# A change to a kernel

A Trainium2 kernel in raw Bass. Each change is traced through the code before it is run; then its result is given, and at the end why.

## The inputs

From the reference program:

~~~python
kernel_name = 'mk_perceiver_d1_seqx_r2_e72c59'
~~~

The reference program's inputs, by name, type and shape:

~~~text
x: float32 [8, 64, 512]
ctx_1024: float32 [8, 1601, 512]
L0_xattn_Wq1: float32 [16, 512, 32]
L0_xattn_Wk1: float32 [16, 512, 32]
L0_xattn_Wv1: float32 [16, 512, 32]
L0_xattn_bv1: float32 [16, 32]
L0_xattn_Wq2: float32 [16, 512, 32]
L0_xattn_Wk2: float32 [16, 512, 32]
L0_xattn_Wv2: float32 [16, 512, 32]
L0_xattn_bv2: float32 [16, 32]
L0_xattn_g1: float32 [512]
L0_xattn_be1: float32 [512]
L0_xattn_g2: float32 [512]
L0_xattn_be2: float32 [512]
L0_xattn_g3: float32 [512]
L0_xattn_be3: float32 [512]
L0_xattn_Wf1: float32 [512, 2048]
L0_xattn_bf1: float32 [2048]
L0_xattn_Wf2: float32 [2048, 512]
L0_xattn_bf2: float32 [512]
L0_attn_Wq: float32 [512, 512]
L0_attn_Wk: float32 [512, 512]
L0_attn_Wv: float32 [512, 512]
L0_attn_conv_q: float32 [512, 4]
L0_attn_conv_k: float32 [512, 4]
L0_attn_conv_v: float32 [512, 4]
L0_attn_Wb: float32 [512, 4]
L0_attn_Wdec: float32 [512, 4]
L0_attn_Wmix: float32 [512, 4]
L0_attn_conv_mix: float32 [4, 4]
L0_attn_mix_bias: float32 [4]
L0_attn_rms_w: float32 [128]
L0_attn_Wo: float32 [512, 512]
L0_ffn_Wg: float32 [512, 8]
L0_ffn_bg: float32 [8]
L0_ffn_W1: float32 [8, 512, 2048]
L0_ffn_W2: float32 [8, 512, 2048]
L0_ffn_W3: float32 [8, 2048, 512]
~~~

## The kernel

This version passes the check below. Parts that the changes do not touch are left out, as marked.

~~~python
from contextlib import ExitStack
import numpy as np
import concourse.bass as bass
import concourse.mybir as mybir
F32 = mybir.dt.float32
F32R = mybir.dt.float32r
U32 = mybir.dt.uint32
ALU = mybir.AluOpType
ACT = mybir.ActivationFunctionType
AX = mybir.AxisListType
P = 128
B, S, D = 8, 64, 512
TOK = B * S
NT = TOK // P
NC = D // P
H, E = 16, 32
NP = H // 2
SCALE = float(E) ** -0.5
CTX = 1601
CW = CTX + 1
G = 256
EPS = 1e-5
MASKED = -3.0e38
HID = 2048
NH = HID // P
GH = 4
NEXP = 8
CAP = int(TOK / NEXP * 1.25)
TAPS = 4
def build(nc, a, out):
    ctx = ExitStack()
    sems = {}
    def sem(name):
        if name not in sems:
            sems[name] = ctx.enter_context(nc.semaphore(name))
        return sems[name]
    base = 2176
    def at(name, offset, shape, dt=F32):
        return nc.alloc_sbuf_tensor_at(name, shape, dt, offset=base + offset)
    sc = ctx.enter_context(nc.psum_tensor("sc", [P, 4, 512], F32))
# ... lines 41 to 43 left out
    bank = [sc[:, 0, :], sc[:, 1, :], sc[:, 2, :], sc[:, 3, :], ring[0][:, :], ring[1][:, :], turnbank[:, :], pv[:, :]]
    ident = at("ident", 0, [P, P])
# ... lines 46 to 50 left out
    nmax = at("nmax", 1536, [P, 2, NP])
    esum = at("esum", 1600, [P, 2, NP])
    rinv = at("rinv", 1664, [P, 2, NP])
    cat = at("cat", 2048, [P, D])
    xa = at("xa", 4096, [P, NT, D])
    R = 12288
    qT = at("qT", R, [P, NC, TOK])
    prob = at("prob", R + 8192, [P, 4, 512])
    wk_h = at("wk_h", R + 16384, [P, NC, D], F32R)
    wk_l = at("wk_l", R + 24576, [P, NC, D], F32R)
    wv_h = at("wv_h", R + 32768, [P, NC, D], F32R)
    wv_l = at("wv_l", R + 40960, [P, NC, D], F32R)
# ... lines 63 to 71 left out
    bv2 = at("bv2", R + 208960, [P, D])
    mix = at("mix", R + 211008, [P, D])
    nm = at("nm", R + 213056, [P, 2, 2, H])
    psum = at("psum", R + 213312, [P, 2, 2, H])
    corr = at("corr", R + 213568, [P, 2, H])
# ... lines 77 to 100 stand in the diff
        return a[name].rearrange("(c p) n -> p c n", p=P)
    def row_dram(name):
        return a[name].partition_broadcast(P)
    block = ctx.enter_context(nc.Block())
    class Chain:
        def __init__(self, eng, name):
            self.eng, self.sem, self.n = eng, sem(name), 0
        def __call__(self, instruction):
            self.n += 1
            instruction.then_inc(self.sem, 1)
            self.eng.wait_ge(self.sem, self.n)
    def over_tiles(v, n=NT):
        return v.unsqueeze(1).to_broadcast([v.shape[0], n, v.shape[1]])
    def over_width(v, w):
        return v.unsqueeze(2).to_broadcast([v.shape[0], v.shape[1], w])
# ... lines 116 to 124 left out
    def norm_apply(dve, n, dst, src, t):
        dve.wait_ge(sem("rstd_ready"), norm_count(n, t))
        return dve.tensor_scalar(dst[:, t, :], src[:, t, :], mv[:, t, 0:1], rstd[:, t:t + 1], ALU.subtract, ALU.mult)
    def norm_center(dve, src, t, gain):
        return dve.scalar_tensor_tensor(src[:, t, :], src[:, t, :], mv[:, t, 0:1], gain, ALU.subtract, ALU.mult)
    def norm_shift(dve, n, dst, src, t, shift):
        dve.wait_ge(sem("rstd_ready"), norm_count(n, t))
        return dve.scalar_tensor_tensor(dst[:, t, :], src[:, t, :], rstd[:, t:t + 1], shift, ALU.mult, ALU.add)
    def norm_affine(dve, link, n, dst, src, t, gain, shift):
        dve.wait_ge(sem("variance_ready"), norm_count(n, t))
        link(norm_center(dve, src, t, gain))
        return norm_shift(dve, n, dst, src, t, shift)
    def sp_self(sp):
# ... lines 138 to 148 stand in the diff
                           pattern=[[-1, P]], channel_multiplier=1).then_inc(sem("ident_ready"), 1)
# ... lines 150 to 165 stand in the diff
        for t in range(NT):
            norm_apply(dve, 0, xa, xin, t).then_inc(sem("normed"), 1)
# ... lines 168 to 289 stand in the diff
            pe.wait_ge(sem("normed"), t + 1)
            for c in range(NC):
                m = pe.transpose(bank[c][:, t * P:(t + 1) * P], xa[:, t, c * P:(c + 1) * P], ident[:, :])
        m.then_inc(sem("turned"), 1)
        pe.wait_ge(sem("turned_copied"), 4)
        for i, b0 in enumerate((0, 4)):
            pe.wait_ge(sem(f"matrix{i}_loaded"), 16)
            for j in range(NC):
# ... lines 298 to 359 stand in the diff
    WIDTHS = (W0, W1)
    FIRST = (0, 512 - W1)
    TILES = (((0, P), (P, P), (2 * P, P)), ((0, P), (P, P), (2 * P, P), (3 * P, W1 - W0)))
    GROUPS = ((0, W0), (W0, W0), (2 * W0, W0), (3 * W0 - 1, W1 + 1))
    NR = 8 * B
# ... lines 365 to 373 left out
    LOADS, JOBS, SEGMENTS = [], [], []
# ... lines 375 to 390 left out
    segment(B - 1, (0, 1), 0, ALL, range(8 * B - 16, 8 * B - 8))
    segment(B - 1, (2,), 1, FAR, range(8 * B - 8, 8 * B - 5))
    segment(B - 1, (3,), 1, NEAR, range(8 * B - 5, 8 * B - 3))
    NX, NJ = len(LOADS), len(JOBS)
    LAST_JOB = [max(k for k in range(NJ) if JOBS[k][1] == x) for x in range(NX)]
    PLAN = [[[] for _ in range(4)] for _ in range(NR)]
    def slots_of(n):
        return 3 if n % 2 else 4
    for first_, last_, rounds_ in SEGMENTS[1:]:
        slots = [(n, s) for n in rounds_ for s in range(slots_of(n))]
# ... lines 401 to 406 stand in the diff
    def value_job(b, c, r):
        return max(k for k in range(NJ) if JOBS[k][0] == "v" and JOBS[k][2] == b
                   and VTILES[JOBS[k][3]][0] == r and JOBS[k][4] in (None, c // 2))
    OWNERS = (("v", "v", "a"), ("v", "a", "v", "a"))
    TURNS = [(n, k) for n in range(NR) for k in range(len(OWNERS[n % 2]))]
# ... lines 412 to 421 left out
    def heads(n):
        c = n % 8 // 2
        return slice(4 * c, 4 * c + 4)
    def score_columns(r):
        return slice(FIRST[r], FIRST[r] + WIDTHS[r])
    X_B = [16 * t + 19 for t in range(NT - 1)]
    def sp_cross(sp):
# ... lines 429 to 435 stand in the diff
                         a["ctxT"][b, :, t0:t0 + w].rearrange("(c p) t -> p c t", p=P)).then_inc(sem(f"ctx_loaded{x % 3}"), 16)
            if x == 4:
                sp.wait_ge(sem("outputs_done"), B)
                for i, name in enumerate(("g2", "be2")):
                    sp.dma_start(rows2[:, i, :], row_dram(name)).then_inc(sem("rows2_loaded"), 16)
    def act_split(act, x):
        w = GROUPS[LOADS[x][1]][1]
        act.wait_ge(sem(f"ctx_loaded{x % 3}"), 16 * (x // 3 + 1))
        if x >= 2:
            act.wait_ge(sem("job_done"), LAST_JOB[x - 2] + 1)
        act.copy(x_h[x % 2][:, :, 0:w], raw[x % 3][:, :, 0:w]).then_inc(sem("ctx_high"), 1)
    def pool_split(pool, x):
        w = GROUPS[LOADS[x][1]][1]
        pool.wait_ge(sem("ctx_high"), x + 1)
# ... lines 450 to 456 stand in the diff
                for k in PLAN[n][s]:
                    if k in LAST_JOB and JOBS[k][1] + 2 < NX:
                        pool_split(pool, JOBS[k][1] + 2)
            if n in X_B:
# ... lines 461 to 465 left out
    def pe_project(pe, k):
        job = JOBS[k]
        x = job[1]
        t0, w = GROUPS[LOADS[x][1]]
        if k >= 2:
            pe.wait_ge(sem("job_copied_v" if k % 2 else "job_copied_a"), k // 2)
        pe.wait_ge(sem("ctx_low"), x + 1)
        if job[0] == "k":
            e = job[3] * P
            for c in range(NC):
                for n, (wt, xt) in enumerate(((wk_h, x_h[x % 2]), (wk_h, x_l[x % 3]), (wk_l, x_h[x % 2]))):
                    m = pe.matmul(ring[k % 2][:, 0:w], wt[:, c, e:e + P], xt[:, c, 0:w],
                                  start=c == 0 and n == 0, stop=c == NC - 1 and n == 2)
        else:
            i, half = job[3], job[4]
            r, j, t = VTILES[i]
            cols = slice(0, D) if half is None else slice(half * G, half * G + G)
            t1 = BASES[r][j] + TILES[r][t][0] - t0
            rows = tile_width(i)
            for c in range(NC):
                for n, (xt, wt) in enumerate(((x_h[x % 2], wv_h), (x_h[x % 2], wv_l), (x_l[x % 3], wv_h))):
                    m = pe.matmul(ring[k % 2][0:rows, 0:cols.stop - cols.start], xt[:, c, t1:t1 + rows], wt[:, c, cols],
                                  start=c == 0 and n == 0, stop=c == NC - 1 and n == 2)
        m.then_inc(sem("job_done"), 1)
    def pe_scores(pe, n):
        b, c, r = n // 8, n % 8 // 2, n % 2
        pe_copied(pe, key_job(b, c, r))
        if n == 0:
            pe.wait_ge(sem("pad_masked"), 1)
            pe.wait_ge(sem("qT_ready"), NC)
        else:
            pe.wait_ge(sem("prob_ready"), 4 * n)
        for j in (0, 1):
            w = W0 if j else WIDTHS[r]
            for i in range(4):
                rows = slice(E * i, E * i + E)
# ... lines 502 to 518 left out
    def pe_outputs(pe, n):
# ... lines 520 to 526 left out
        for j in (0, 1):
            count = len(tiles) - r * j
            for t in range(count):
                i = tile_index(r, j, t)
                rows = tile_width(i)
                for h in range(4):
                    q = (2 * r + j) * S
                    m = pe.matmul(pv[E * h:E * h + E, q:q + S], v[b % 2][0:rows, i, (4 * c + h) * E:(4 * c + h + 1) * E],
                                  pT[0:rows, h * len(tiles) + t, j * S:j * S + S], start=t == 0, stop=t == count - 1)
        m.then_inc(sem("outputs_done"), 1)
    def pe_fold(pe, g):
        pe.wait_ge(sem("outputs_copied"), g + 1)
        for r in (0, 1):
            for j in (0, 1):
                m = pe.matmul(pv[S * j:S * j + S, 2 * P + r * P:3 * P + r * P], part[:, g % 2, (2 * r + j) * S:(2 * r + j + 1) * S],
# ... lines 542 to 551 stand in the diff
            for k in range(max(LAST_JOB[0] + 2, LAST_JOB[x - 1] + 1), LAST_JOB[x] + 1):
                pe_project(pe, k)
            if x >= 2:
                pe_turn_probs(pe, 0, x - 2)
# ... lines 556 to 577 left out
    def job_views(k):
# ... lines 579 to 584 left out
        i, half = job[3], job[4]
        cols = slice(0, D) if half is None else slice(half * G, half * G + G)
        rows = tile_width(i)
        return v[b % 2][0:rows, i, cols], ring[k % 2][0:rows, 0:cols.stop - cols.start]
    def turned_views(n, k):
        rows = block_rows(n)
        return pT[0:rows, 4 * k:4 * k + 4, :].rearrange("p t w -> p (t w)"), turnbank[0:rows, :]
    def act_jobs(act, jobs):
        for k in jobs:
            if k % 2 == 0:
                act.wait_ge(sem("job_done"), k + 1)
                dst, src = job_views(k)
                act.copy(dst, src).then_inc(sem("job_copied_a"), 1)
            if k in LAST_JOB and JOBS[k][1] + 2 < NX:
                act_split(act, JOBS[k][1] + 2)
    def act_turned(act, n, k):
        if turn_owner(n, k) == "a":
            act.wait_ge(sem("tiles_turned"), turn_index(n, k) + 1)
            dst, src = turned_views(n, k)
            act.copy(dst, src).then_inc(sem("turned_a"), 1)
    def act_exp(act, n, i):
# ... lines 606 to 611 left out
        act.activation(prob[:, i, 0:WIDTHS[r]], sc[:, i, score_columns(r)], ACT.Exp, bias=nm[:, b % 2, r, h:h + 1],
                       accum_out=psum[:, b % 2, r, h:h + 1]).then_inc(sem("prob_ready"), 1)
    def act_correction(act, g):
        b, c = g // 4, g % 4
        act.wait_ge(sem("shift_ready"), g + 1)
        act.activation(corr[:, b % 2, 4 * c:4 * c + 4], shift[:, b % 2, 4 * c:4 * c + 4], ACT.Exp)\
           .then_inc(sem("corr_ready"), 1)
    def act_part(act, g):
        act.wait_ge(sem("outputs_done"), B + 2 * g + 2)
        act.copy(part[:, g % 2, :], pv[:, 0:2 * P]).then_inc(sem("outputs_copied"), 1)
    def act_join(act, b):
# ... lines 623 to 631 stand in the diff
                act_jobs(act, jobs[:3])
                act_exp(act, 0, 0)
                act_exp(act, 0, 1)
                act_jobs(act, jobs[3:5])
                act_exp(act, 0, 2)
                act_exp(act, 0, 3)
                act_jobs(act, jobs[5:])
# ... lines 639 to 664 left out
    def dve_jobs(dve, jobs):
        for k in jobs:
            if k % 2:
                dve.wait_ge(sem("job_done"), k + 1)
                dst, src = job_views(k)
                dve.tensor_copy(dst, src).then_inc(sem("job_copied_v"), 1)
    def dve_turned(dve, n, k):
        if turn_owner(n, k) == "v":
            dve.wait_ge(sem("tiles_turned"), turn_index(n, k) + 1)
            dst, src = turned_views(n, k)
            dve.tensor_copy(dst, src).then_inc(sem("turned_v"), 1)
# ... lines 676 to 692 left out
    def dve_mix(dve, link, g):
# ... lines 694 to 703 left out
        dve.tensor_tensor(mixed, folded[:, 1, :, :], mixed, ALU.add).then_inc(sem("group_mixed"), 1)
# ... lines 705 to 707 left out
    def dve_join_shift(dve, link, b):
# ... lines 709 to 711 left out
        dve.tensor_tensor(jf[:, 1, :], jf[:, 2, :], own, ALU.subtract).then_inc(sem("join_shift"), 1)
    def dve_join_factors(dve, link, b):
# ... lines 714 to 717 left out
        link(dve.reciprocal(jf[:, 2, :], jf[:, 1, :]))
        link(dve.tensor_tensor(jf[:, 0, :], jf[:, 0, :], jf[:, 2, :], ALU.mult))
    def dve_join_scale(dve, link, b):
        mixed = mix[:, :].rearrange("p (h e) -> p h e", h=H)
        dve.wait_ge(sem("group_mixed"), 4 * (b + 1))
        link(dve.tensor_tensor(mixed, mixed, over_width(jf[:, 0, :], E), ALU.mult))
    def dve_join_add(dve, link, b):
        k, t = b % 2, b // 2
        r, o = slice(k * S, k * S + S), slice(S - k * S, P - k * S)
        link(dve.tensor_copy(cat[r, :], mix[o, :]))
# ... lines 728 to 737 stand in the diff
                dve_jobs(dve, jobs[:1])
                dve_max(dve, link, 0)
                dve_jobs(dve, jobs[1:])
            if x >= 2:
# ... lines 742 to 795 left out
    def sp_ffn(sp):
        sp.wait_ge(sem("job_done"), NJ)
        sp.dma_start(wf1[:, :, :], w_dram("wf1")).then_inc(sem("matrix0_loaded"), 16)
        sp.dma_start(wf2[:, :, :], w_dram("wf2")).then_inc(sem("matrix1_loaded"), 16)
        sp.wait_ge(sem("outputs_done"), B + NR)
        sp.dma_start(bf2[:, :], row_dram("bf2")).then_inc(sem("rows_loaded"), 16)
        sp.dma_start(bf1[:, :], a["bf1"]).then_inc(sem("rows_loaded"), 16)
        for i, name in enumerate(("g3", "be3")):
            sp.dma_start(rows3[:, i, :], row_dram(name)).then_inc(sem("rows_loaded"), 16)
        sp.dma_start(xres[:, :, :], x_dram).then_inc(sem("x_loaded"), 16)
    def pe_turn(pe, src, n):
        for t in range(NT):
            pe.wait_ge(sem("normed"), NT * n + t + 1)
# ... lines 809 to 811 left out
    def copy_turned(eng, copy, n, chunks, dst):
        eng.wait_ge(sem("turned"), n + 1)
        for c in chunks:
            copy(dst[:, c, :], bank[c]).then_inc(sem("turned_copied"), 1)
# ... lines 816 to 833 left out
    def dve_x_b_end(dve, t):
        norm_shift(dve, 2, xa, xa, t, rows2[:, 1, :]).then_inc(sem("normed"), 1)
    def dve_ffn(dve, link):
        def split(k):
            full, hi, lo = split_views(*SPLITS[k])
            dve.wait_ge(sem("split_high"), 2 + (k + 1 if k < 2 else NC + k + 1))
            dve.tensor_tensor(lo, full, hi.bitcast(F32), ALU.subtract).then_inc(sem("split_low"), 1)
# ... lines 841 to 844 left out
        for c in range(NC):
            dve.wait_ge(sem("split_high"), 2 + 2 + c + 1)
            dve.tensor_tensor(xb_l[:, c, :], bank[c], xb_h[:, c, :].bitcast(F32), ALU.subtract)\
               .then_inc(sem("turned_copied"), 1)
        dve_xor(dve, link)
        dve.wait_ge(sem("rows_loaded"), 64 + 64)
        dve.wait_ge(sem("normed"), 2 * NT + NT)
# ... lines 852 to 861 left out
        for t in range(NT + 1):
# ... lines 863 to 866 left out
            if t >= 1:
                norm_apply(dve, 4, tmp, xa, t - 1).then_inc(sem("normed"), 1)
    def act_ffn(act):
        act.wait_ge(sem("matrix0_loaded"), 32)
        act.wait_ge(sem("round_scored"), NR)
        for what, m in SPLITS:
            full, hi, lo = split_views(what, m)
            if what == "second" and m == 0:
                act.wait_ge(sem("turned"), 3)
                for c in range(NC):
                    act.copy(xb_h[:, c, :], bank[c]).then_inc(sem("split_high"), 1)
                act.wait_ge(sem("rows_loaded"), 64 + 64)
                act.wait_ge(sem("matrix1_loaded"), 32)
            if what == "hidden":
                act.wait_ge(sem("hid_done"), m + 1)
                if m >= 2:
                    act.wait_ge(sem("split_low"), 2 + SPLITS.index(("hidden", m - 2)) + 1)
                    act.wait_ge(sem("down_products"), m - 1)
                act.activation(full, bank[m % 4], ACT.Relu, bias=bf1[:, m:m + 1])
                act.activation(hi, bank[m % 4], ACT.Relu, bias=bf1[:, m:m + 1]).then_inc(sem("split_high"), 1)
            else:
                if m >= 2:
                    act.wait_ge(sem("hid_done" if what == "first" else "down_products"), m - 1)
                act.copy(hi, full).then_inc(sem("split_high"), 1)
    def pe_ffn(pe):
        pe_turn(pe, xa, 2)
        pe.wait_ge(sem("turned_copied"), 12)
        def hidden(m):
            pe.wait_ge(sem("split_low"), 2 + SPLITS.index(("first", m)) + 1)
# ... lines 896 to 900 left out
        def down(m):
            pe.wait_ge(sem("split_low"), 2 + SPLITS.index(("second", m)) + 1)
            pe.wait_ge(sem("split_low"), 2 + SPLITS.index(("hidden", m)) + 1)
# ... lines 904 to 960 left out
    def sp_delta(sp):
        sp.wait_ge(sem("normed"), 3 * NT)
        for i, name in enumerate(("dwk", "dwq", "dwv")):
            sp.dma_start(dw[i][:, :, :], w_dram(name)).then_inc(sem("dw_loaded"), 16)
        for i, name in enumerate(("conv_k", "conv_q", "conv_v")):
            sp.dma_start(conv[:, i, :, :], a[name]).then_inc(sem("delta_small_loaded"), 16)
        sp.dma_start(wgates[:, :, :], w_dram("wgates")).then_inc(sem("delta_small_loaded"), 16)
# ... lines 968 to 970 left out
        sp.dma_start(wg[:, :, :], w_dram("wg")).then_inc(sem("delta_small_loaded"), 16)
        sp.dma_start(bg[:, :], row_dram("bg")).then_inc(sem("delta_small_loaded"), 16)
        sp.dma_start(dwo[:, :, :], w_dram("dwo")).then_inc(sem("dw_loaded"), 16)
    def pool_masks(pool, link):
        pool.wait_ge(sem("outputs_done"), B + NP * B)
        link(pool.iota(zint[:, 0, :], pattern=[[0, P]], base=0, channel_multiplier=1))
        pool.iota(zint[:, 1, :], pattern=[[1, P]], base=0, channel_multiplier=0).then_inc(sem("indices_ready"), 1)
        pool.wait_ge(sem("xor_ready"), 1)
        link(pool.affine_select(out=Z[:, 0, :], in_=Z[:, 0, :], compare_op=ALU.is_gt, fill=0.0, base=0,
                                pattern=[[-1, P]], channel_multiplier=1))
        link(pool.affine_select(out=Z[:, 1, :], in_=Z[:, 1, :], compare_op=ALU.is_gt, fill=0.0, base=0,
                                pattern=[[1, P]], channel_multiplier=-1))
# ... lines 983 to 994 left out
        pool.affine_select(out=sel[:, :, :], in_=sel[:, :, :], compare_op=ALU.not_equal, fill=1.0, base=0,
                           pattern=[[-1, GH], [0, P]], channel_multiplier=1).then_inc(sem("masks_ready"), 1)
# ... lines 997 to 1037 left out
    def dve_delta(dve, link):
# ... lines 1039 to 1041 left out
        for i, g in enumerate((beta, gamma)):
            dve.wait_ge(sem("gate_tanh"), i + 1)
            dve.tensor_scalar(g[:, :], g[:, :], 0.5, 0.5, ALU.mult, ALU.add).then_inc(sem("gates_ready"), 1)
# ... lines 1045 to 1055 left out
        dve.scalar_tensor_tensor(mixr[:, :], trow[:, :], 1.0, mixr[:, :], ALU.add, ALU.mult).then_inc(sem("mix_silu"), 1)
        dve.wait_ge(sem("mix_tanh"), 2)
        dve.tensor_scalar(mixr[:, :], trow[:, :], 0.5, 0.5, ALU.mult, ALU.add).then_inc(sem("gates_ready"), 1)
# ... lines 1059 to 1062 left out
        def dst(n):
# ... lines 1064 to 1107 left out
        for t in range(NT):
            dve.wait_ge(sem("n_ready"), t + 1)
            link(dve.tensor_tensor(four3(xm, t), four3(nT_s, t), over_tiles(mask1[:, :], 4), ALU.mult))
            dve.tensor_tensor(four3(xm, t), over_tiles(ident[:, :], 4), four3(xm, t), ALU.subtract).then_inc(sem("xm_started"), 1)
            dve.wait_ge(sem("nT_ready"), t + 1)
            link(dve.tensor_tensor(four3(xmT, t), four3(nT_all, t), over_tiles(masks[:, 0, :], 4), ALU.mult))
            dve.tensor_tensor(four3(xmT, t), over_tiles(ident[:, :], 4), four3(xmT, t), ALU.subtract).then_inc(sem("xm_started"), 1)
        for t in range(NT):
            dve.wait_ge(sem("qk_done"), t + 1)
            dve.tensor_tensor(four3(qk, t), bank3(turn_bank[t]), over_tiles(incl[:, :], 4), ALU.mult).then_inc(sem("qk_ready"), 1)
# ... lines 1118 to 1125 left out
        for l in range(1, len(LEVELS) - 1):
            for t in range(NT):
                n = NT * (l - 1) + t
                if l < len(LEVELS) - 2:
                    dve.wait_ge(sem("w_done"), n + 1)
                    dve.tensor_tensor(four(xm, t), four(xm, t), bank[4 + t % 2], ALU.subtract).then_inc(sem("xm_ready"), 1)
                dve.wait_ge(sem("wT_done"), n + 1)
                dve.tensor_tensor(four(xmT, t), four(xmT, t), bank[6 + t % 2], ALU.subtract).then_inc(sem("xmT_ready"), 1)
# ... lines 1134 to 1140 left out
        for t in range(NT):
            dve.wait_ge(sem("r2_done"), t + 1)
            dve.tensor_tensor(four(rbuf, t), four(rbuf, t), bank[t], ALU.subtract).then_inc(sem("u_ready"), 1)
# ... lines 1144 to 1151 left out
        for t in range(NT + 1):
            if t < NT:
# ... lines 1154 to 1156 left out
                dve.tensor_scalar(of_tile, of_tile, 1.0 / P, EPS, ALU.mult, ALU.add).then_inc(sem("mean_square"), 1)
# ... lines 1158 to 1161 left out
        for c in (0, 1):
            dve.wait_ge(sem("turned"), 5)
            dve.tensor_scalar(kf[:, c, :], bank[c], rmsw[:, 0:1], None, ALU.mult).then_inc(sem("turned_copied"), 1)
        for t in range(NT):
# ... lines 1166 to 1168 left out
            norm_apply(dve, 5, n2, xa, t).then_inc(sem("normed"), 1)
# ... lines 1170 to 1214 left out
            act.activation(kf[:, c, :], bank[c], ACT.Copy, scale=rmsw[:, 0:1]).then_inc(sem("turned_copied"), 1)
    def pe_delta(pe):
        pe_turn(pe, tmp, 3)
        pe.wait_ge(sem("turned_copied"), 16)
# ... lines 1219 to 1334 left out
        pe.wait_ge(sem("turned_copied"), 20)
# ... lines 1336 to 1341 left out
    FB = HID // D
# ... lines 1343 to 1403 left out
        eng.wait_ge(sem("split_high"), 2 + len(SPLITS) + NC + i + 1)
        return eng.tensor_tensor(w_lo[n % NSLOT][:, :, :], w_raw[n % NSLOT][:, :, :], w_hi[i % 4][:, :, :].bitcast(F32),
                                 ALU.subtract)
    def pool_experts(pool, link):
        pool.wait_ge(sem("turned"), 5)
        link(pool.memset(upper[:, :], 1.0))
        link(pool.affine_select(out=upper[:, :], in_=upper[:, :], compare_op=ALU.is_ge, fill=0.0, base=0,
                                pattern=[[1, P]], channel_multiplier=-1))
# ... lines 1412 to 1419 left out
            piece_low(dve, i).then_inc(sem("split_low"), 1)
# ... lines 1421 to 1499 left out
    def pe_experts(pe):
        pe_turn(pe, n2, 4)
        pe.wait_ge(sem("turned_copied"), 24)
# ... lines 1503 to 1516 left out
        half = NEXP // 2
# ... lines 1518 to 1527 left out
            pe.wait_ge(sem("split_low"), 2 + len(SPLITS) + i + 1)
# ... lines 1529 to 1627 left out
            act.copy(w_hi[i % 4][:, :, :], w_raw[n % NSLOT][:, :, :]).then_inc(sem("split_high"), 1)
    def act_experts(act):
        for t in range(NT):
            act.wait_ge(sem("normed"), 4 * NT + t + 1)
# ... lines 1632 to 1645 left out
        def turned_high(s):
            act.wait_ge(sem("h_turned"), s + 1)
            f = slice(4 * (s % FB), 4 * (s % FB) + 4)
            dst = hT_f[:, :, :] if s % FB == FB - 1 else hT_h[:, f, :]
# ... lines 1650 to 1685 left out
        link = Chain(pool, "pool_chain")
# ... lines 1687 to 1694 left out
        link = Chain(dve, "dve_chain")
# ... lines 1696 to 1748 left out
~~~

## The check

Each version is built for the chip and then run in the instruction-level simulator with its race detector on. The run must end, and the outputs must be finite and agree with the reference within bounds. A version can fail by a data race, a semaphore race, a deadlock, NaN or inf, wrong values, a read of memory that it has not written, or a refusal by the build. The simulator fills memory that was never written with NaN and refuses most reads of bytes that still belong to an earlier tile.

## Change 1, to the kernel above

~~~diff
--- before.py
+++ after.py
@@ -77,24 +77,24 @@
     shift = at("shift", R + 213696, [P, 2, H])
     den = at("den", R + 213824, [P, 2, H])
     jf = at("jf", R + 213952, [P, 3, H])
-    K0 = R + 80064
-    xin = at("xin", K0, [P, NT, D])
-    nT = at("nT", K0 + 8192, [P, NC, TOK])
-    w_in = [at(f"w_in{i}", K0 + 16384 + 8192 * i, [P, NC, D]) for i in range(3)]
-    kT1 = at("kT1", K0 + 40960, [P, NC, TOK])
-    v1 = at("v1", K0 + 49152, [P, NT, D])
-    s1 = at("s1", K0 + 57344, [P, 2, 512])
-    p1 = at("p1", K0 + 61440, [P, 2, 512])
-    pT1 = at("pT1", K0 + 65536, [P, 1024])
-    mask = at("mask", K0 + 69632, [P, S])
-    bv1 = at("bv1", K0 + 69888, [P, D])
-    g1 = at("g1", K0 + 71936, [P, D])
-    be1 = at("be1", K0 + 73984, [P, D])
-    wq2 = at("wq2", K0 + 76032, [P, NC, D])
-    wk2 = at("wk2", K0 + 84224, [P, NC, D])
-    wv2 = at("wv2", K0 + 92416, [P, NC, D])
-    sa = at("sa", K0 + 100608, [P, NT, D])
-    qb1 = at("qb1", R + 8192, [P, B, NP, P])
+    qT1 = at("qT1", R, [P, NC, TOK])
+    kT1 = at("kT1", R + 8192, [P, NC, TOK])
+    bv1 = at("bv1", R + 73728, [P, D])
+    g1 = at("g1", R + 75776, [P, D])
+    be1 = at("be1", R + 77824, [P, D])
+    mask = at("mask", R + 79872, [P, NC, S])
+    w_in = [at(f"w_in{i}", R + 90112 + 8192 * i, [P, NC, D]) for i in range(3)]
+    nT = at("nT", R + 115744, [P, NC, TOK])
+    sa = at("sa", R + 123936, [P, NT, D])
+    p1 = at("p1", R + 132128, [P, 2, 1024])
+    xin = at("xin", R + 145472, [P, NT, D])
+    wk2 = at("wk2", R + 153664, [P, NC, D])
+    wv2 = at("wv2", R + 161856, [P, NC, D])
+    v1 = at("v1", R + 172096, [P, NT, H, E + 1])
+    v1s = at("v1s", R + 180544, [P, NT, H, E + 1])
+    s1 = at("s1", R + 188992, [P, 1024])
+    pT1 = at("pT1", R + 193088, [P, 1024])
+    wq2 = at("wq2", R + 198720, [P, NC, D])
     x_dram = a["x"].rearrange("b s d -> (b s) d").rearrange("(t p) d -> p t d", p=P)
     out_dram = out.rearrange("b s d -> (b s) d").rearrange("(t p) d -> p t d", p=P)
     def w_dram(name):
@@ -138,11 +138,10 @@
         sp.dma_start(xin[:, :, :], x_dram).then_inc(sem("x_loaded"), 16)
         for i, name in enumerate(("wq1", "wk1", "wv1")):
             sp.dma_start(w_in[i][:, :, :], w_dram(name)).then_inc(sem(f"matrix{i}_loaded"), 16)
-        for dst, name in ((bv1, "bv1"), (g1, "g1"), (be1, "be1")):
+        for dst, name in ((bv1, "bv1"), (g1, "g1"), (be1, "be1"), (bv2, "bv2")):
             sp.dma_start(dst[:, :], row_dram(name)).then_inc(sem("rows_loaded"), 16)
-        sp.dma_start(bv2[:, :], row_dram("bv2")).then_inc(sem("rows_loaded"), 16)
-        for dst, name in ((wq2, "wq2"), (wk2, "wk2"), (wv2, "wv2")):
-            sp.dma_start(dst[:, :, :], w_dram(name)).then_inc(sem("w2_loaded"), 16)
+        sp.dma_start(wk2[:, :, :], w_dram("wk2")).then_inc(sem("wk2_loaded"), 16)
+        sp.dma_start(wv2[:, :, :], w_dram("wv2")).then_inc(sem("wv2_loaded"), 16)
     def pool_self(pool, link):
         link(pool.memset(ident[:, :], 0.0))
         pool.affine_select(out=ident[:, :], in_=ident[:, :], compare_op=ALU.not_equal, fill=1.0, base=0,
@@ -150,16 +149,26 @@
         link(pool.memset(mhalf[:, :], -0.5))
         for t in range(NT):
             norm_rstd(pool, link, 0, t)
-        link(pool.memset(mask[:, :], 0.0))
+        link(pool.memset(mask[:, :, :], 0.0))
         for i, half in enumerate((slice(0, S), slice(S, P))):
-            pool.affine_select(out=mask[half, :], in_=mask[half, :], compare_op=ALU.is_ge, fill=MASKED, base=0,
-                               pattern=[[-1, S]], channel_multiplier=1).then_inc(sem("mask_ready"), 1)
+            pool.affine_select(out=mask[half, :, :], in_=mask[half, :, :], compare_op=ALU.is_ge, fill=MASKED, base=0,
+                               pattern=[[0, NC], [-1, S]], channel_multiplier=1).then_inc(sem("mask_ready"), 1)
             pool.wait_ge(sem("mask_ready"), i + 1)
+        for i, v_ in enumerate((v1, v1s)):
+            pool.memset(v_[:, :, :, E:E + 1], 1.0).then_inc(sem("ones_ready"), 1)
+            pool.wait_ge(sem("ones_ready"), i + 1)
         link(pool.memset(ones[:, :], 1.0))
+        pool_split(pool, 0)
+        pool_split(pool, 1)
         for t in range(NT):
             norm_rstd(pool, link, 1, t)
+    def values_copies(eng, copy, t):
+        eng.wait_ge(sem("self_proj_done"), 2 * NC + t + 1)
+        for dst, to, of in ((v1, 0, 0), (v1s, 0, S), (v1s, S, 0)):
+            n = P if dst is v1 else S
+            copy(dst[to:to + n, t, :, 0:E], bank[4 + t][of:of + n, :].rearrange("p (h e) -> p h e", h=H))\
+                .then_inc(sem("v1_copied"), 1)
     def dve_self(dve, link):
-        dve.memset(qb1[:, 0:B // 2, :, :], 0.0).then_inc(sem("qb1_zeroed"), 1)
         dve.wait_ge(sem("x_loaded"), 16)
         for t in range(NT):
             norm_stats(dve, link, xin, t)
@@ -168,122 +177,98 @@
         for c in (0, 1):
             dve.wait_ge(sem("turned"), 1)
             dve.tensor_copy(nT[:, c, :], bank[c]).then_inc(sem("turned_copied"), 1)
-        dve.memset(qb1[:, B // 2:B, :, :], 0.0).then_inc(sem("qb1_zeroed"), 1)
-        dve.wait_ge(sem("qb1_zeroed"), 2)
-        for c in range(NC):
+        dve.wait_ge(sem("rows_loaded"), 64)
+        dve.wait_ge(sem("normed"), NT)
+        link(dve.tensor_tensor(xa[:, :, :], xa[:, :, :], over_tiles(bv1[:, :]), ALU.add))
+        for c in (0, 1):
             dve.wait_ge(sem("self_proj_done"), c + 1)
-            for g in (0, 1):
-                dve.tensor_scalar(qb1[32 * g:32 * g + 32, :, 2 * c + g // 2, (g % 2) * S:(g % 2) * S + S],
-                                  bank[c][32 * g:32 * g + 32, :].rearrange("p (b s) -> p b s", b=B),
-                                  SCALE, None, ALU.mult).then_inc(sem("qb1_filled_v"), 1)
+            dve.tensor_scalar(qT1[:, c, :], bank[c], SCALE, None, ALU.mult).then_inc(sem("self_qk_copied"), 1)
+        dve.wait_ge(sem("split_high"), 1)
+        dve.tensor_tensor(wk_l[:, :, :], wk2[:, :, :], wk_h[:, :, :].bitcast(F32), ALU.subtract).then_inc(sem("split_low"), 1)
         for c in (0, 1):
             dve.wait_ge(sem("self_proj_done"), NC + c + 1)
-            dve.tensor_copy(kT1[:, c, :], bank[4 + c]).then_inc(sem("self_kv_copied"), 1)
-        for t in (0, 1):
-            dve.wait_ge(sem("self_proj_done"), 2 * NC + t + 1)
-            dve.tensor_copy(v1[:, t, :], bank[t]).then_inc(sem("self_kv_copied"), 1)
-        def score_rows(b):
-            return s1[:, b % 2, :].rearrange("p (h t) -> p h t", h=NP)
-        def maxima(b):
-            k, rows = b % 2, score_rows(b)
-            dve.wait_ge(sem("scores_done"), b + 1)
-            if b >= 2:
-                dve.wait_ge(sem("p1_ready"), b - 1)
-            link(dve.tensor_tensor(rows, bank[k].rearrange("p (h t) -> p h t", h=NP), over_tiles(mask[:, :], NP), ALU.add))
-            link(dve.tensor_reduce(nmax[:, k, :], rows, AX.X, ALU.max, negate=True))
-        def take_maxima(b):
-            dve.tensor_tensor(score_rows(b), score_rows(b), over_width(nmax[:, b % 2, :], S), ALU.add)\
-               .then_inc(sem("s1_ready"), 1)
-        def copy_turned_probs(b):
-            r = slice((b % 2) * S, (b % 2) * S + S)
-            dve.wait_ge(sem("probs_turned"), b + 1)
-            dve.tensor_copy(pT1[r, 0:512], bank[2 + 2 * (b % 2)][0:S, :]).then_inc(sem("probs_copied_v"), 1)
-        def rest(b):
-            k, r = b % 2, slice((b % 2) * S, (b % 2) * S + S)
-            dve.wait_ge(sem("p1_ready"), b + 1)
-            link(dve.tensor_reduce(esum[:, k, :], p1[:, k, :].rearrange("p (h t) -> p h t", h=NP), AX.X, ALU.add))
-            link(dve.reciprocal(rinv[:, k, :], esum[:, k, :]))
-            dve.wait_ge(sem("outputs_done"), b + 1)
-            for odd in (0, 1):
-                q = slice(odd * S, odd * S + S)
-                dve.tensor_tensor(sa[r, b // 2, :].rearrange("p (n h e) -> p n h e", n=NP, h=2)[:, :, odd, :],
-                                  bank[6 + k][q, :].rearrange("p (n h e) -> p n h e", n=NP, h=2)[:, :, odd, :],
-                                  over_width(rinv[q, k, :], E), ALU.mult).then_inc(sem("sa_written"), 1)
-        dve.wait_ge(sem("mask_ready"), 2)
-        for b in (0, 1):
-            maxima(b)
-            take_maxima(b)
-        for t in range(NT):
-            copy_turned_probs(2 * t)
-            copy_turned_probs(2 * t + 1)
-            for b in (2 * t + 2, 2 * t + 3):
-                if b < B:
-                    maxima(b)
-                    take_maxima(b)
-            rest(2 * t)
-            rest(2 * t + 1)
-            dve.wait_ge(sem("sa_written"), 4 * (t + 1))
-            if t == 0:
-                dve.wait_ge(sem("rows_loaded"), 64)
-                dve.wait_ge(sem("normed"), NT)
-            link(dve.tensor_tensor(sa[:, t, :], sa[:, t, :], bv1[:, :], ALU.add))
+            dve.tensor_copy(kT1[:, c, :], bank[4 + c]).then_inc(sem("self_qk_copied"), 1)
+        nmax16 = nmax[:, :, :].rearrange("p a b -> p (a b)")
+        def shifted(t):
+            dve.wait_ge(sem("scores_done"), t + 1)
+            if t > 0:
+                dve.wait_ge(sem("p1_ready"), t)
+            else:
+                dve.wait_ge(sem("mask_ready"), 2)
+            dve.tensor_tensor(s1[:, :].rearrange("p (i k) -> p i k", i=4), sc[:, :, 0:G],
+                              over_tiles(mask[:, :, :].rearrange("p c k -> p (c k)"), 4), ALU.add).then_inc(sem("s1_masked"), 1)
+            dve.wait_ge(sem("s1_masked"), t + 1)
+            link(dve.tensor_reduce(nmax16, s1[:, :].rearrange("p (h k) -> p h k", h=H), AX.X, ALU.max, negate=True))
+            dve.tensor_tensor(s1[:, :].rearrange("p (h k) -> p h k", h=H), s1[:, :].rearrange("p (h k) -> p h k", h=H),
+                              over_width(nmax16, S), ALU.add).then_inc(sem("s1_ready"), 1)
+        shifted(0)
+        dve.wait_ge(sem("split_high"), 2)
+        dve.tensor_tensor(wv_l[:, :, :], wv2[:, :, :], wv_h[:, :, :].bitcast(F32), ALU.subtract).then_inc(sem("split_low"), 1)
+        values_copies(dve, dve.tensor_copy, 0)
+        shifted(1)
+        values_copies(dve, dve.tensor_copy, 2)
+        def normalised(t):
+            dve.wait_ge(sem("outputs_done"), 2 * (t + 1))
+            for q in (0, 1):
+                out = bank[6 + q][:, 0:8 * (E + 1)].rearrange("p (m e) -> p m e", e=E + 1)
+                link(dve.reciprocal(rinv[:, q, :], out[:, :, E]))
+                dve.tensor_tensor(sa[:, t, :].rearrange("p (m q n) -> p m q n", m=2, q=2)[:, :, q, :].rearrange("p m (i e) -> p m i e", i=4),
+                                  out[:, :, 0:E].rearrange("p (m i) e -> p m i e", m=2),
+                                  rinv[:, q, :].rearrange("p (m i) -> p m i", m=2).unsqueeze(3).to_broadcast([P, 2, 4, E]),
+                                  ALU.mult).then_inc(sem("sa_written"), 1)
+            dve.wait_ge(sem("sa_written"), 2 * (t + 1))
             link(dve.tensor_tensor(sa[:, t, :], sa[:, t, :], xa[:, t, :], ALU.add))
             norm_stats(dve, link, sa, t)
             norm_affine(dve, link, 1, xa, sa, t, g1[:, :], be1[:, :]).then_inc(sem("normed"), 1)
+        for t in range(NT):
+            if t + 2 < NT:
+                shifted(t + 2)
+            normalised(t)
+        dve_jobs(dve, EARLY)
         for c in (0, 1):
             dve.wait_ge(sem("turned"), 2)
             dve.tensor_copy(nT[:, c, :], bank[c]).then_inc(sem("turned_copied"), 1)
-        dve.wait_ge(sem("split_high"), 1)
-        dve.tensor_tensor(wk_l[:, :, :], wk2[:, :, :], wk_h[:, :, :].bitcast(F32), ALU.subtract).then_inc(sem("split_low"), 1)
-        dve.wait_ge(sem("split_high"), 2)
-        dve.tensor_tensor(wv_l[:, :, :], wv2[:, :, :], wv_h[:, :, :].bitcast(F32), ALU.subtract).then_inc(sem("split_low"), 1)
     def act_self(act):
         for c in (2, 3):
             act.wait_ge(sem("turned"), 1)
             act.copy(nT[:, c, :], bank[c]).then_inc(sem("turned_copied"), 1)
-        act.wait_ge(sem("qb1_zeroed"), 2)
-        for c in range(NC):
+        for c in (2, 3):
             act.wait_ge(sem("self_proj_done"), c + 1)
-            for g in (2, 3):
-                act.mul(qb1[32 * g:32 * g + 32, :, 2 * c + g // 2, (g % 2) * S:(g % 2) * S + S],
-                        bank[c][32 * g:32 * g + 32, :].rearrange("p (b s) -> p b s", b=B),
-                        SCALE).then_inc(sem("qb1_filled_a"), 1)
+            act.mul(qT1[:, c, :], bank[c], SCALE).then_inc(sem("self_qk_copied"), 1)
+        act.wait_ge(sem("wk2_loaded"), 16)
+        act.copy(wk_h[:, :, :], wk2[:, :, :]).then_inc(sem("split_high"), 1)
         for c in (2, 3):
             act.wait_ge(sem("self_proj_done"), NC + c + 1)
-            act.copy(kT1[:, c, :], bank[4 + c]).then_inc(sem("self_kv_copied"), 1)
-        for t in (2, 3):
-            act.wait_ge(sem("self_proj_done"), 2 * NC + t + 1)
-            act.copy(v1[:, t, :], bank[t]).then_inc(sem("self_kv_copied"), 1)
-        def exponentials(b):
-            k = b % 2
-            act.wait_ge(sem("s1_ready"), b + 1)
-            if b >= 2:
-                act.wait_ge(sem("probs_turned"), b - 1)
-                act.wait_ge(sem("sa_written"), 2 * (b - 1))
-            act.activation(p1[:, k, :], s1[:, k, :], ACT.Exp).then_inc(sem("p1_ready"), 1)
-        def copy_turned_probs(b):
-            r = slice((b % 2) * S, (b % 2) * S + S)
-            act.wait_ge(sem("probs_turned"), b + 1)
-            act.copy(pT1[r, 512:1024], bank[3 + 2 * (b % 2)][0:S, :]).then_inc(sem("probs_copied_a"), 1)
+            act.copy(kT1[:, c, :], bank[4 + c]).then_inc(sem("self_qk_copied"), 1)
+        def exponentials(t):
+            act.wait_ge(sem("s1_ready"), t + 1)
+            if t >= 2:
+                act.wait_ge(sem("probs_turned"), t - 1)
+            act.activation(p1[:, t % 2, :], s1[:, :], ACT.Exp).then_inc(sem("p1_ready"), 1)
+        act.wait_ge(sem("wv2_loaded"), 16)
+        act.copy(wv_h[:, :, :], wv2[:, :, :]).then_inc(sem("split_high"), 1)
         exponentials(0)
+        values_copies(act, act.copy, 1)
         exponentials(1)
-        for t in range(NT):
-            copy_turned_probs(2 * t)
-            copy_turned_probs(2 * t + 1)
-            for b in (2 * t + 2, 2 * t + 3):
-                if b < B:
-                    exponentials(b)
+        act_split(act, 0)
+        values_copies(act, act.copy, 3)
+        act_split(act, 1)
+        for t in range(NT):
+            act.wait_ge(sem("probs_turned"), t + 1)
+            if t >= 1:
+                act.wait_ge(sem("outputs_done"), 2 * t)
+            for q in (0, 1):
+                act.copy(pT1[:, q * 512:(q + 1) * 512], bank[4 + q]).then_inc(sem("probs_copied"), 1)
+            if t + 2 < NT:
+                exponentials(t + 2)
+        act_jobs(act, EARLY[:1])
         for c in (2, 3):
             act.wait_ge(sem("turned"), 2)
             act.copy(nT[:, c, :], bank[c]).then_inc(sem("turned_copied"), 1)
-        act.wait_ge(sem("outputs_done"), B)
-        act.wait_ge(sem("w2_loaded"), 48)
-        act.copy(wk_h[:, :, :], wk2[:, :, :]).then_inc(sem("split_high"), 1)
-        act.copy(wv_h[:, :, :], wv2[:, :, :]).then_inc(sem("split_high"), 1)
-        act_split(act, 0)
+        act_jobs(act, EARLY[1:])
         for c in range(NC):
             act.wait_ge(sem("self_proj_done"), 2 * NC + NT + c + 1)
-            act.mul(qT[:, c, :], bank[4 + c], SCALE).then_inc(sem("qT_ready"), 1)
+            act.mul(qT[:, c, :], bank[c], SCALE).then_inc(sem("qT_ready"), 1)
     def pe_self(pe):
         pe.wait_ge(sem("ident_ready"), 1)
         for t in range(NT):
@@ -298,62 +283,73 @@
                 for c in range(NC):
                     m = pe.matmul(bank[b0 + j], w_in[i][:, c, j * P:(j + 1) * P], nT[:, c, :], start=c == 0, stop=c == NC - 1)
                 m.then_inc(sem("self_proj_done"), 1)
+        def scores(t):
+            if t > 0:
+                pe.wait_ge(sem("s1_masked"), t)
+            for c in range(NC):
+                for j in (0, 1):
+                    for i in range(4):
+                        rows, b = slice(E * i, E * i + E), 2 * t + j
+                        m = pe.matmul(sc[S * j:S * j + S, i, c * S:(c + 1) * S], qT1[rows, c, b * S:(b + 1) * S],
+                                      kT1[rows, c, b * S:(b + 1) * S], start=True, stop=True)
+            m.then_inc(sem("scores_done"), 1)
+        def values(t):
+            for c in range(NC):
+                m = pe.matmul(bank[4 + t], nT[:, c, t * P:(t + 1) * P], w_in[2][:, c, :], start=c == 0, stop=c == NC - 1)
+            m.then_inc(sem("self_proj_done"), 1)
+        def turn_probs(t):
+            pe.wait_ge(sem("p1_ready"), t + 1)
+            if t == 0:
+                pe.wait_ge(sem("v1_copied"), 3 * NT)
+            else:
+                pe.wait_ge(sem("probs_copied"), 2 * t)
+            for u in range(8):
+                m = pe.transpose(bank[4 + u // 4][:, (u % 4) * P:(u % 4 + 1) * P], p1[:, t % 2, u * P:(u + 1) * P], ident[:, :])
+            m.then_inc(sem("probs_turned"), 1)
+        def outputs(t):
+            pe.wait_ge(sem("probs_copied"), 2 * (t + 1))
+            if t > 0:
+                pe.wait_ge(sem("sa_written"), 2 * t)
+            else:
+                pe.wait_ge(sem("ones_ready"), 2)
+            for m_ in (0, 1):
+                for i in range(4):
+                    for j in (0, 1):
+                        for q in (0, 1):
+                            rows, u, h, k = slice(q * S, q * S + S), 2 * i + m_, 8 * m_ + 4 * q + i, 4 * m_ + i
+                            vv = v1 if q == j else v1s
+                            m = pe.matmul(bank[6 + q][j * S:j * S + S, k * (E + 1):(k + 1) * (E + 1)],
+                                          pT1[rows, u * P + j * S:u * P + j * S + S], vv[rows, t, h, :], start=True, stop=True)
+                            if (m_, i, j) == (1, 3, 1):
+                                m.then_inc(sem("outputs_done"), 1)
+        pe.wait_ge(sem("self_qk_copied"), 2 * NC)
+        scores(0)
         pe.wait_ge(sem("matrix2_loaded"), 16)
-        for t in range(NT):
-            pe.wait_ge(sem("qb1_filled_v"), 2 * (t + 1))
-            pe.wait_ge(sem("qb1_filled_a"), 2 * (t + 1))
-            for c in range(NC):
-                m = pe.matmul(bank[t], nT[:, c, t * P:(t + 1) * P], w_in[2][:, c, :], start=c == 0, stop=c == NC - 1)
-            m.then_inc(sem("self_proj_done"), 1)
-        def scores(b):
-            if b >= 2:
-                pe.wait_ge(sem("s1_ready"), b - 1)
-            for p in range(NP):
-                m = pe.matmul(bank[b % 2][:, p * S:(p + 1) * S], qb1[:, b, p, :], kT1[:, p // 2, b * S:(b + 1) * S],
-                              start=True, stop=True)
-            m.then_inc(sem("scores_done"), 1)
-        def turn_probs(b):
-            k = b % 2
-            pe.wait_ge(sem("p1_ready"), b + 1)
-            if b >= 2:
-                pe.wait_ge(sem("probs_copied_v"), b - 1)
-                pe.wait_ge(sem("probs_copied_a"), b - 1)
-            for p in range(NP):
-                m = pe.transpose(bank[2 + 2 * k + p // 4][0:S, (p % 4) * P:(p % 4 + 1) * P], p1[:, k, p * S:(p + 1) * S],
-                                 ident[:, :])
-            m.then_inc(sem("probs_turned"), 1)
-        def both_outputs(t):
-            pe.wait_ge(sem("probs_copied_v"), 2 * t + 2)
-            pe.wait_ge(sem("probs_copied_a"), 2 * t + 2)
-            if t >= 1:
-                pe.wait_ge(sem("sa_written"), 4 * t)
-            for p in range(NP):
-                for k in (0, 1):
-                    r = slice(k * S, k * S + S)
-                    m = pe.matmul(bank[6 + k][:, p * S:(p + 1) * S], pT1[r, p * P:(p + 1) * P], v1[r, t, p * S:(p + 1) * S],
-                                  start=True, stop=True)
-                    if p == NP - 1:
-                        m.then_inc(sem("outputs_done"), 1)
-        pe.wait_ge(sem("self_kv_copied"), NC + NT)
-        scores(0)
+        values(0)
+        values(1)
         scores(1)
-        for t in range(NT):
-            turn_probs(2 * t)
-            turn_probs(2 * t + 1)
-            for b in (2 * t + 2, 2 * t + 3):
-                if b < B:
-                    scores(b)
-            both_outputs(t)
+        values(2)
+        values(3)
+        for t in range(NT):
+            turn_probs(t)
+            if t + 2 < NT:
+                scores(t + 2)
+            outputs(t)
+        pe.wait_ge(sem("split_low"), 2)
+        for k in EARLY[:2]:
+            pe_project(pe, k)
         for t in range(NT):
             pe.wait_ge(sem("normed"), 1 * NT + t + 1)
             for c in range(NC):
                 m = pe.transpose(bank[c][:, t * P:(t + 1) * P], xa[:, t, c * P:(c + 1) * P], ident[:, :])
         m.then_inc(sem("turned"), 1)
+        for k in EARLY[2:]:
+            pe_project(pe, k)
         pe.wait_ge(sem("turned_copied"), 8)
-        pe.wait_ge(sem("w2_loaded"), 48)
+        pe.wait_ge(sem("wq2_loaded"), 16)
         for j in range(NC):
             for c in range(NC):
-                m = pe.matmul(bank[4 + j], wq2[:, c, j * P:(j + 1) * P], nT[:, c, :], start=c == 0, stop=c == NC - 1)
+                m = pe.matmul(bank[j], wq2[:, c, j * P:(j + 1) * P], nT[:, c, :], start=c == 0, stop=c == NC - 1)
             m.then_inc(sem("self_proj_done"), 1)
     W0, W1 = 384, 449
     BASES = ((0, W0), (3 * W0, 2 * W0))
@@ -401,6 +397,7 @@
         for k in range(first_, last_):
             n, s = slots[(k - first_) * len(slots) // (last_ - first_)]
             PLAN[n][s].append(k)
+    EARLY = range(3)
     def key_job(b, c, r):
         return max(k for k in range(NJ) if JOBS[k][0] == "k" and JOBS[k][2:4] == (b, c)
                    and LOADS[JOBS[k][1]][1] // 2 == r)
@@ -429,7 +426,8 @@
         for x, (b, g) in enumerate(LOADS):
             t0, w = GROUPS[g]
             if x == 2:
-                sp.wait_ge(sem("normed"), NT)
+                sp.dma_start(wq2[:, :, :], w_dram("wq2")).then_inc(sem("wq2_loaded"), 16)
+                sp.wait_ge(sem("normed"), 2 * NT)
             elif x > 2:
                 sp.wait_ge(sem("job_done"), LAST_JOB[x - 3] + 1)
             sp.dma_start(raw[x % 3][:, :, 0:w],
@@ -450,7 +448,7 @@
         pool.tensor_tensor(x_l[x % 3][:, :, 0:w], raw[x % 3][:, :, 0:w], x_h[x % 2][:, :, 0:w].bitcast(F32), ALU.subtract)\
             .then_inc(sem("ctx_low"), 1)
     def pool_cross(pool, link):
-        for x in range(6):
+        for x in range(2, 6):
             pool_split(pool, x)
         for n in range(NR):
             for s in range(4):
@@ -542,10 +540,7 @@
                               ident[:, :], start=True, stop=True)
         m.then_inc(sem("cross_folded"), 1)
     def pe_cross(pe):
-        pe.wait_ge(sem("split_low"), 2)
-        for k in range(LAST_JOB[0] + 2):
-            if k < 2:
-                pe.wait_ge(sem("qT_ready"), k + 1)
+        for k in range(len(EARLY), LAST_JOB[0] + 2):
             pe_project(pe, k)
         pe_scores(pe, 0)
         for x in (1, 2, 3):
@@ -623,9 +618,8 @@
         act.wait_ge(sem("join_shift"), b + 1)
         act.activation(jf[:, 0, :], jf[:, 1, :], ACT.Exp).then_inc(sem("join_ready"), 1)
     def act_cross(act):
-        act_split(act, 1)
         for x in (0, 1, 2, 3):
-            jobs = range(LAST_JOB[x - 1] + 1 if x else 0, LAST_JOB[x] + 1)
+            jobs = range(LAST_JOB[x - 1] + 1 if x else len(EARLY), LAST_JOB[x] + 1)
             if x != 1:
                 act_jobs(act, jobs)
             else:
@@ -728,10 +722,10 @@
         link(dve.tensor_tensor(cat[r, :], cat[r, :], mix[r, :], ALU.add))
         dve.tensor_tensor(xa[r, t, :], xa[r, t, :], cat[r, :], ALU.add).then_inc(sem("cross_added"), 1)
     def dve_cross(dve, link):
-        dve.wait_ge(sem("turned_copied"), 8)
+        dve.wait_ge(sem("qT_ready"), NC)
         dve.memset(sc[S:P, :, FIRST[1] + W0:512], MASKED).then_inc(sem("pad_masked"), 1)
         for x in (0, 1, 2, 3):
-            jobs = range(LAST_JOB[x - 1] + 1 if x else 0, LAST_JOB[x] + 1)
+            jobs = range(LAST_JOB[x - 1] + 1 if x else len(EARLY), LAST_JOB[x] + 1)
             if x != 1:
                 dve_jobs(dve, jobs)
             else:
~~~

### Trace

1. Hunks in order.
- SBUF map: `qb1` goes; `qT1` (on `qT`), `kT1` (on `prob`), `mask` [P,4,64], `v1`/`v1s` [P,4,16,33], `p1` [P,2,1024], `s1` [P,1024]; every offset moves.
- `sp_self`: `w2_loaded` becomes `wk2_loaded`, `wv2_loaded`; the `wq2` load leaves.
- `pool_self`: wider mask, `ones_ready`, `pool_split` 0 and 1; new `values_copies`.
- `dve_self`, `act_self`: per-tile attention, `self_qk_copied`, `s1_masked`, `probs_copied`, early weight splits, `EARLY` jobs, `qT` read from banks 0-3.
- `pe_self`: scores in `sc`, values in banks 4-7, turns in 4-5, outputs in 6-7, `pe_project` 0-2, query projection into banks 0-3.
- `EARLY = range(3)`.
- `sp_cross`: `wq2` load at x == 2, then `normed` >= 8.
- `pool_cross`, `pe_cross`, `act_cross`, `dve_cross`: ranges start later; the pad memset waits on `qT_ready`.

2. New layout, offsets from R. `bv1` 73728, `g1` 75776, `be1` 77824, `mask` 79872-80896. `w_in` 90112-114688, `nT` 115744-123936, `sa` to 132128, `p1` to 140320. `xin` 145472-153664, `wk2` to 161856, `wv2` to 170048. `v1` is 4·16·33·4 = 8448 bytes: 172096-180544, `v1s` to 188992, `s1` to 193088, `pT1` to 197184. `wq2` 198720-206912 ends below `bv2` at 208960. No two overlap and the top does not grow. The offsets of `raw`, `x_h`, `x_l`, the cross keys and `v` are left out, so their overlap with live self buffers cannot be tested.

3. Counts tied to constants. `outputs_done`: `(m_, i, j) == (1, 3, 1)` holds for q = 0 and 1, so 2 per tile, 8 = B in total, as `B + 2 * g + 2` and `B + NR` expect. `rows_loaded` stays 64. `split_high` and `split_low` get 2 each. `self_proj_done`: Q 1-4, K 5-8, values 9-12, query 13-16, all from PE in that order. `turned_copied` reaches 4, then 8.

4. Shared counters. `self_qk_copied` is waited at 8, its full total. `v1_copied` at 12 = 4 tiles × 3. `probs_copied` comes from ACT alone in pairs; turn t waits 2t, and pair t cannot start before turn t. `sa_written` likewise is waited at whole pairs. No wait is met by a partial mix.

5. Banks. Values write banks 4-7 after `pe.wait_ge(sem("self_qk_copied"), 2 * NC)`, so the `kT1` copies are done. Tiles 0, 2 are copied by DVE and 1, 3 by ACT, on different banks. `turn_probs(0)` waits `v1_copied` 12, which also frees banks 6-7 for `outputs(0)`. `scores(t)` waits `s1_masked` t: t = 1 needs 1, t = 3 needs 3. `pe_project` 0, 1 write banks 4-5 after `outputs(3)` waited `probs_copied` 8. The second xa turn into banks 0-3 waits `normed` 5, raised after `shifted(2)`; tile 1's turn waits 6, after `shifted(3)`. Does tile 0's turn clash with `shifted(3)` reading `sc`? PE has already passed `turn_probs(3)`, which waits `p1_ready` 4, downstream of `s1_masked` 4. That closes it.

6. Concurrent PE tiles. In `scores`, row tile i writes bank i; the j halves are column tiles. In `outputs`, row half q writes bank 6+q. The Trainium skill, PSUM, forbids different row tiles in one bank at once; each bank here has one row tile. Every matmul has start and stop, so cleared bits harm nothing. Operand starts agree: `qT1` and `kT1` share `rows`, as do `pT1` and `vv`. Output width 8·33 = 264 <= 512.

7. Values. Head of chunk c, rows 32i, is 4c+i. `s1` block index is 4i+c. Turn u covers blocks 2u, 2u+1: with u = 2i+m_, row half q is c = 2m_+q, head 8m_+4q+i, equal to `h`. Columns `u*P + j*S` are batch j's queries. For q == j, `v1` rows q hold batch j; otherwise `v1s` rows q hold the swapped half, batch j again. `sa` column (m, q, i, e) is head 8m+4q+i. The mask pattern gives p − k >= 0 per half, repeated over c. `bv1` is added into `xa` after `turned` and `normed` 4; the normalised probabilities sum to 1, so the residual is unchanged. All `sc[:, :, 0:G]` columns and all 33 `v1` columns are written before use.

8. SBUF reuse. `shifted(t)` rewrites `s1` after `p1_ready` t. `p1[t % 2]` is rewritten after `probs_turned` t−1. `pT1` is rewritten after `outputs_done` 2t; MATMULs finish in order per the Trainium skill, TensorE. `nmax16` rewrite in `shifted(t)` follows `p1_ready` t, downstream of its reader. `rinv` rewrite follows `sa_written`. `nT` rewrite waits `turned` 2. `qT` over `qT1` follows all scores on PE. `wk_h`..`wv_l` no longer share with `qb1`, so the dropped `outputs_done` wait has nothing printed to guard.

9. Deadlock test. ACT runs `exponentials(1)`, `act_split(0)`, copies of tile 3, `act_split(1)`; these need loads 0 and 1, which SP issues with no wait. Pool then needs `ctx_high` 1, 2 before `norm_rstd(1, t)`; ACT reaches both without any norm. DVE order shifted 2, normalised 0, shifted 3, normalised 1: `shifted(2)` needs scores(2), issued after `turn_probs(0)`, needing `v1_copied` 12, whose DVE part comes earlier. `outputs(1)` needs `sa_written` 2 from normalised 0; `shifted(3)` needs scores(3), issued before `outputs(1)`, and `p1_ready` 3, needing `probs_turned` 1. No cycle.

10. Early jobs. Job 0 is copied by ACT, job 1 by DVE, both before their `turned` 2 waits; PE issues 0, 1 before the turn. Job 2 waits `job_copied_a` 1, job 3 `job_copied_v` 1. If job 0-2 were in `LAST_JOB`, `act_split(2)` would need load 2, gated on `normed` 8, which DVE raises unaided. Job 0's copy is ordered only after all self matmuls and `outputs(3)`'s waits, not after `normalised(3)`; a destination over `sa` would race, and that offset is left out.

11. `wq2` DMA has no wait; 198720 onward has no printed earlier user. Load 2 waits `normed` 8, after all self work but `nT` and `wq2`. The pad memset in `sc` now waits `qT_ready` 4, after ACT read banks 0-3, and `pe_scores(0)` waits `pad_masked`. The dropped `qT_ready` wait in `pe_cross` guarded banks 4-5, no longer used by the query projection.

12. Legality. The half-swapping copies have one input, start at 0 or 64, fp32. Each DVE op takes at most one PSUM tensor. Patterns stay within three free dims. The pool mask ops are ordered by `link` and `mask_ready`; `v1` ones and copies touch disjoint columns.

13. No fault follows from the printed lines. The riskiest printed access is the xa turn into banks 0-3 against `shifted(3)`, closed by `pe.wait_ge(sem("p1_ready"), t + 1)`. The remaining risk lies in the left-out cross offsets under the early loads and jobs. The forecast is a pass.

Verdict before the run: it passes the check (chance of passing: 66 in 100).

### Result

The version passed the check. It also gave the right result on a Trainium2 chip.

## Why change 1 passed

A near version failed with a data race:

~~~text
PsumBankConflict: PSUM bank conflict (core 0): Activation READ(ring0) and the earlier DVE READ(ring0) both use PSUM bank 4, partitions 0-31, and nothing orders them: the earlier instruction is DVE instruction #26 and engine Activation is only synchronized with DVE instructions through #23.
Prior Instruction I-928 : DVE TensorCopy out=[dt.float32@v1s_105_set+135168:[[2112, 64], [33, 16], [1, 32]]] in=[dt.float32@ring0_set:[[512, 64], [1, 512]]]  update:S[v1_copied]++1
Current Instruction I-3631 : ACT TensorCopy wait:S[self_proj_done]>=9 out=[dt.float32@v1_104_set:[[2112, 64], [33, 16], [1, 32]]] in=[dt.float32@ring0_set:[[512, 64], [1, 512]]]  update:S[v1_copied]++1
~~~

From that version to this one (the hunks that bear on the fault; one other is left out):

~~~diff
--- before.py
+++ after.py
@@ -163,9 +163,10 @@
         for t in range(NT):
             norm_rstd(pool, link, 1, t)
-    def values_copy(copy, t, swapped, half):
-        to = slice(half * S, half * S + S)
-        of = slice(S - half * S, P - half * S) if swapped else to
-        dst = (v1s if swapped else v1)[to, t, :, 0:E]
-        copy(dst, bank[4 + t][of, :].rearrange("p (h e) -> p h e", h=H)).then_inc(sem("v1_copied"), 1)
+    def values_copies(eng, copy, t):
+        eng.wait_ge(sem("self_proj_done"), 2 * NC + t + 1)
+        for dst, to, of in ((v1, 0, 0), (v1s, 0, S), (v1s, S, 0)):
+            n = P if dst is v1 else S
+            copy(dst[to:to + n, t, :, 0:E], bank[4 + t][of:of + n, :].rearrange("p (h e) -> p h e", h=H))\
+                .then_inc(sem("v1_copied"), 1)
     def dve_self(dve, link):
         dve.wait_ge(sem("x_loaded"), 16)
@@ -201,16 +202,10 @@
             dve.tensor_tensor(s1[:, :].rearrange("p (h k) -> p h k", h=H), s1[:, :].rearrange("p (h k) -> p h k", h=H),
                               over_width(nmax16, S), ALU.add).then_inc(sem("s1_ready"), 1)
-        def values_swapped(t, halves):
-            dve.wait_ge(sem("self_proj_done"), 2 * NC + t + 1)
-            for half in halves:
-                values_copy(dve.tensor_copy, t, True, half)
         shifted(0)
         dve.wait_ge(sem("split_high"), 2)
         dve.tensor_tensor(wv_l[:, :, :], wv2[:, :, :], wv_h[:, :, :].bitcast(F32), ALU.subtract).then_inc(sem("split_low"), 1)
-        values_swapped(0, (0, 1))
-        values_swapped(1, (0,))
+        values_copies(dve, dve.tensor_copy, 0)
         shifted(1)
-        values_swapped(2, (0, 1))
-        values_swapped(3, (0,))
+        values_copies(dve, dve.tensor_copy, 2)
         def normalised(t):
             dve.wait_ge(sem("outputs_done"), 2 * (t + 1))
@@ -251,19 +246,11 @@
                 act.wait_ge(sem("probs_turned"), t - 1)
             act.activation(p1[:, t % 2, :], s1[:, :], ACT.Exp).then_inc(sem("p1_ready"), 1)
-        def values(t):
-            act.wait_ge(sem("self_proj_done"), 2 * NC + t + 1)
-            for half in (0, 1):
-                values_copy(act.copy, t, False, half)
-            if t % 2:
-                values_copy(act.copy, t, True, 1)
         act.wait_ge(sem("wv2_loaded"), 16)
         act.copy(wv_h[:, :, :], wv2[:, :, :]).then_inc(sem("split_high"), 1)
         exponentials(0)
-        values(0)
-        values(1)
+        values_copies(act, act.copy, 1)
         exponentials(1)
         act_split(act, 0)
-        values(2)
-        values(3)
+        values_copies(act, act.copy, 3)
         act_split(act, 1)
         for t in range(NT):
~~~

The place most open to a fault is the evacuation of the value banks. Each tile's product in `bank[4 + t]` is read three times: once straight into `v1`, twice half-swapped into `v1s`. The deciding rule comes from the Trainium skill, PSUM: two engines may not use one bank and quadrant at once, read against read included. The message applies the same rule.

`values_copies` gives all three reads of a tile to one engine. `values_copies(dve, dve.tensor_copy, 0)` and tile 2 keep DVE on banks 4 and 6. `values_copies(act, act.copy, 1)` and tile 3 keep ACT on banks 5 and 7.

The near version split each tile's copies between the engines: ACT wrote `v1` and, for odd tiles, `half` 1 of `v1s`; DVE wrote the rest of `v1s`. `values_swapped(0, (0, 1))` on DVE and `values(0)` on ACT both read bank 4. Both waited on `self_proj_done` at 2·4 + 0 + 1 = 9, which orders each after PE but not after the other. I-928 is the DVE copy with `half` 1: it reads partitions 0-63 of `ring0` and writes `v1s` at 135168 = 64 · 2112, partition 64. I-3631 is ACT's straight copy of the same partitions into `v1`. ACT's earlier wait on `s1_ready` covers `shifted(0)` only, and DVE's copies come after it.

By the skill, an overlap on a chip raises `PSUM_COLLISION` and can return wrong data; no chip run of the near version is shown.

The trace in hindsight. Step 5 decided it: tiles 0, 2 on DVE, tiles 1, 3 on ACT, on different banks. Step 13 named the xa turn as riskiest; the near run failed at the value copies.

Step 8, "`wk_h`..`wv_l` no longer share with `qb1`": `wv_l` never did. `qb1` spanned R + 8192 to R + 40960, where `wv_l` starts.

Step 10, "which DVE raises unaided": `normalised` waits `outputs_done` from PE, and `norm_shift` waits `rstd_ready`. The same step's "after all self matmuls" is too wide: `pe_self` issues the query projection after `pe_project` 0, so job 0's copy follows only the attention matmuls.

Step 9, "without any norm": ACT first waits `turned` 1, which follows the round 0 norm. Only the round 1 norm is not needed, and that is enough to rule out the cycle.

Steps 2, 10 and 11 rested on left-out cross offsets. The simulator run found no race under the early loads and jobs, which settles those doubts for the check.

To carry over. When a change divides the copies out of a PSUM result between DVE and ACT, list bank and quadrant for each copy: a shared wait on the producing matmul does not order the two readers, so each bank and quadrant needs one reading engine or a wait between them.
